# A change to a kernel

A Trainium2 kernel in raw Bass. Each change is traced through the code before it is run; then its result is given, and at the end why.

## The inputs

From the reference program:

~~~python
kernel_name = 'mk_sandwich_d1_jaxref_r8_2dea79'
~~~

The reference program's inputs, by name, type and shape:

~~~text
L0_attn_x: float32 [8, 256, 128]
L0_attn_Wk: float32 [128, 128]
L0_attn_bk: float32 [128]
L0_attn_Wq: float32 [128, 128]
L0_attn_bq: float32 [128]
L0_attn_Wv: float32 [128, 128]
L0_attn_bv: float32 [128]
L0_attn_Wlr: float32 [128, 1]
L0_attn_blr: float32 [1]
L0_attn_W1: float32 [128, 128]
L0_attn_b1: float32 [128]
L0_attn_W2: float32 [128, 128]
L0_attn_b2: float32 [128]
L0_ffn_ln_g: float32 [128]
L0_ffn_ln_b: float32 [128]
L0_ffn_rW: float32 [128, 8]
L0_ffn_rb: float32 [8]
L0_ffn_W1: float32 [8, 128, 256]
L0_ffn_b1: float32 [8, 256]
L0_ffn_W2: float32 [8, 256, 128]
L0_ffn_b2: float32 [8, 128]
~~~

## The kernel

This version passes the check below. Parts that the changes do not touch are left out, as marked.

~~~python
from contextlib import ExitStack
import concourse.bass as bass
from concourse import mybir
ALU = mybir.AluOpType
ACT = mybir.ActivationFunctionType
AX_X = mybir.AxisListType.X
F32 = mybir.dt.float32
F32R = mybir.dt.float32r
ENG = mybir.EngineType
P = 128
BLOCK = 512
LN_EPS = 1e-5
LR = 0.01
WD = 0.01
MAX_ALR = 0.1
ADAM_EPS = 1e-8
def widths(D, E, HF):
    packs = []
    for names in ((("Wk", D), ("Wv", D), ("W1", D), ("Wlr", D), ("blr", 1), ("vectors", 7 + E * HF // D)),
                  (("W2", D), ("W2T", D), ("Wq", D), ("rW", E), ("rb", E), ("b2", D))):
        pack, first = {}, 0
        for name, width in names:
            pack[name] = (first, width)
            first += width
        packs.append((pack, first))
    return packs
def memory_and_experts(nc, x, early, late, fW1, fW2, out):
    B, S, D = x.shape
    E, H, HF = fW1.shape
    N = B * S
    T = N // P
    NB = N // BLOCK
    TB = BLOCK // P
    C = HF // P
    assert D == P and H == P and T == NB * TB
    UNITS = NB * E * C
    UB = E * C
    PIECES = 4
    GRAD_SCALE = 2.0 * MAX_ALR / D
    x_v = x.rearrange("b s d -> (b s) d").rearrange("(p t) d -> p t d", p=P)
    out_v = out.rearrange("b s d -> (b s) d").rearrange("(p t) d -> p t d", p=P)
    with ExitStack() as ctx:
        def sb(name, shape, dt=F32):
            return ctx.enter_context(nc.sbuf_tensor(name, shape, dt))
        def sem(name):
            return ctx.enter_context(nc.semaphore(name))
        bank = [ctx.enter_context(nc.psum_tensor(f"bank{i}", [P, BLOCK], F32)) for i in range(8)]
        x_tok = sb("x_tok", [P, T, D])
        xn_tok = sb("xn_tok", [P, T, D])
        x1_tok = xn_tok
# ... lines 51 to 73 left out
        w_pad = qT[:].rearrange("p (t d) -> p t d", d=P)
        z_hi = sb("z_hi", [P, N], F32R)
        z_lo = sb("z_lo", [P, N], F32R)
        wT = sb("wT", [P, N], F32R)
# ... lines 78 to 83 left out
        def buffers(*tensors):
            return [tensor[:, i * BLOCK:(i + 1) * BLOCK] for tensor in tensors for i in range(NB)]
        g_buf = buffers(sig1, h1T, k_tok[:].rearrange("p t d -> p (t d)"))
        t_buf = buffers(s1, sig2)
        G_RING, T_RING, SPLIT_RING = len(g_buf), len(t_buf), 5
        oT = s2
        y_tok = xnT[:].rearrange("p (t d) -> p t d", d=D)
        hi_buf = [sb(f"hi_buf{i}", [P, BLOCK], F32R) for i in range(SPLIT_RING)]
        lo_buf = [sb(f"lo_buf{i}", [P, BLOCK], F32R) for i in range(SPLIT_RING)]
        ident = sb("ident", [P, P])
# ... lines 94 to 96 left out
        def part(pack, at, name):
            first, width = at[name]
            return pack[:, first:first + width]
        wk_sb, wv_sb, w1_sb, wlr_b, blr_b, cols = (part(early_sb, early_at, n) for n in early_at)
        w2_sb, w2T_sb, wq_sb, rw_sb, rb_b, b2_stack = (part(late_sb, late_at, n) for n in late_at)
# ... lines 102 to 105 left out
        gbs = sb("gbs", [P, 2])
        gb_tmp = sb("gb_tmp", [P, 2])
        bn = sb("bn", [P, 2])
        b2_hi = sb("b2_hi", [P, H], F32R)
        b2_lo = sb("b2_lo", [P, H], F32R)
        stats = sb("stats", [P, T, 6])
        LX, LR_, L1, LZ, LY = range(5)
        mv = sb("mv", [P, 5, T, 2])
        vpe = sb("vpe", [P, 5, T])
        rstd = sb("rstd", [P, 5, T])
        shift = sb("shift", [P, 2, T])
        minus_half = sb("minus_half", [P, TB])
# ... lines 118 to 120 left out
        w_hi = sb("w_hi", [P, T, E], F32R)
# ... lines 122 to 124 left out
        out_done = sem("out_done")
        zeroed, ident_ready, half_ready, table_ready, ramp_ready, wpad_zero = (sem(n) for n in (
            "zeroed", "ident_ready", "half_ready", "table_ready", "ramp_ready", "wpad_zero"))
        sel_ready, fw_hi_done, fw_lo_done, b2hi_done, b2lo_done = (sem(n) for n in (
            "sel_ready", "fw_hi_done", "fw_lo_done", "b2hi_done", "b2lo_done"))
        dve_step = sem("dve_step")
        vpe_ready = [sem(f"vpe_ready{i}") for i in range(5)]
        rstd_ready = [sem(f"rstd_ready{i}") for i in range(5)]
# ... lines 133 to 142 left out
        rz1_mm, rsig1_ready, rh1_done, rz2_mm, rsig2_ready, r_done, r_tr = (sem(n) for n in (
            "rz1_mm", "rsig1_ready", "rh1_done", "rz2_mm", "rsig2_ready", "r_done", "r_tr"))
# ... lines 145 to 147 left out
        lg_mm, lg_shift, ex_ready, w_ready, w_tr, wT_ready = (sem(n) for n in (
            "lg_mm", "lg_shift", "ex_ready", "w_ready", "w_tr", "wT_ready"))
        rs1_done, rs2_done, shift_ready, lg_read, dp_done = (sem(n) for n in (
            "rs1_done", "rs2_done", "shift_ready", "lg_read", "dp_done"))
        h_mm, g_done, wb_mm, t_done, hi_done, lo_done, y_mm = (sem(n) for n in (
            "h_mm", "g_done", "wb_mm", "t_done", "hi_done", "lo_done", "y_mm"))
        oT_ready, o_tr, y_ready, yn_done = (sem(n) for n in (
            "oT_ready", "o_tr", "y_ready", "yn_done"))
        TURNS = [("x", 0), ("x", 1), ("x", 2)]
        for w in range(NB + 1):
            TURNS += [turn for turn in (("dz2", w - 1), ("k", w), ("h1", w), ("dz1", w - 1), ("x", w + 3))
                      if 0 <= turn[1] < NB]
        def turn(kind, b):
            return TURNS.index((kind, b))
        WARM_UP = 24
        KEEP = (8, 10, 8, 34, 2, 2, 0, 6)
        Y_TR, Y_STATS, Y_NORM = 1, 2, 5
        ROUTER, EXP, ROUTE, ROUTE_STEPS, W_TR = (3, 0, 0), (3, 1, 1), (5, 3, 3), (5, 4, 4), 10
        R_TR, NORM_R, RESIDUAL, NORM_Z, Z_TR, Z_LOW = 3, 5, 8, 11, 13, 14
        RZ1, RZ2 = (0, 1, 2, 0), (3, 5, 6, 2)
        H_AHEAD, WB_AHEAD, T_AHEAD, HI_AHEAD, LO_AHEAD = 10, 5, 4, 4, 3
        def tiles(b):
            return range(TB * b, TB * b + TB)
        def cut(tensor, b):
            return tensor[:, b * BLOCK:(b + 1) * BLOCK]
        def tok(tensor, b):
            return tensor[:, TB * b:TB * b + TB, :]
        def col(i):
            return cols[:, i:i + 1]
        def bank3(i):
            return bank[i][:].rearrange("p (t d) -> p t d", d=P)
        block = ctx.enter_context(nc.Block())
        @block.sync
        def _(sp):
            def load_x(b):
                sp.dma_start(tok(x_tok, b), tok(x_v, b)).then_inc(x_in[b], 16)
            load_x(0)
            sp.dma_start(early_sb[:], early).then_inc(early_in, 16)
            load_x(1)
            load_x(2)
            sp.dma_start(late_sb[:], late).then_inc(late_in, 16)
            load_x(3)
            sp.dma_start(fW_raw[:].rearrange("p (e f) -> p e f", f=HF),
                         fW1.rearrange("e h f -> h e f")).then_inc(fw1_in, 16)
            sp.wait_ge(fw_lo_done, PIECES)
            sp.dma_start(fW_raw[:].rearrange("p (e h) -> p e h", h=H),
                         fW2.rearrange("e (c f) h -> f (e c) h", f=P)).then_inc(fw2_in, 16)
            for b in range(NB):
                sp.wait_ge(yn_done, b + 1)
                sp.dma_start(tok(out_v, b), tok(x1_tok, b)).then_inc(out_done, 16)
            sp.wait_ge(out_done, 16 * NB)
        @block.gpsimd
        def _(pool):
            pool.memset(ident[:], 0.0).then_inc(zeroed, 1)
            pool.wait_ge(zeroed, 1)
            pool.affine_select(out=ident[:], in_=ident[:], compare_op=ALU.not_equal, fill=1.0, base=0,
                               pattern=[[-1, P]], channel_multiplier=1).then_inc(ident_ready, 1)
            pool.memset(minus_half[:], -0.5).then_inc(half_ready, 1)
            pool.wait_ge(half_ready, 1)
            def rsqrt(ln, b):
                pool.wait_ge(vpe_ready[ln], b + 1)
                pool.tensor_tensor(rstd[:, ln, TB * b:TB * b + TB], vpe[:, ln, TB * b:TB * b + TB],
                                   minus_half[:], ALU.pow).then_inc(rstd_ready[ln], 1)
            rsqrt(LX, 0)
            rsqrt(LX, 1)
            rsqrt(LX, 2)
            rsqrt(LX, 3)
            pool.iota(ramp[:], pattern=[[0, TB], [-1, E]], base=E, channel_multiplier=0,
                      allow_small_or_imprecise_dtypes=True).then_inc(ramp_ready, 1)
            def split_weights(layer, piece, loaded, hi, lo):
                if piece == 0:
                    pool.wait_ge(loaded, 16)
                s = slice(piece * E * HF // PIECES, (piece + 1) * E * HF // PIECES)
                pool.tensor_scalar(hi[:, s], fW_raw[:, s], 1.0, 0.0, ALU.mult, ALU.add).then_inc(fw_hi_done, 1)
                pool.wait_ge(fw_hi_done, layer * PIECES + piece + 1)
                pool.tensor_tensor(lo[:, s], fW_raw[:, s], hi[:, s].bitcast(F32),
                                   ALU.subtract).then_inc(fw_lo_done, 1)
            pieces = [(0, piece, fw1_in, fW1_hi, fW1_lo) for piece in range(PIECES)]
            pieces += [(1, piece, fw2_in, fW2_hi, fW2_lo) for piece in range(PIECES)]
            split_weights(*pieces[0])
            for w in range(NB):
                pool.wait_ge(h1_done, w + 1)
                pool.wait_ge(vT_ready, w + 1)
                pool.tensor_tensor(cut(hvT, w), cut(h1T, w), cut(vT, w), ALU.subtract).then_inc(hv_done, 1)
                split_weights(*pieces[w + 1])
                pool.wait_ge(u2_done, w + 1)
                pool.tensor_tensor(cut(d2T, w), cut(s2, w), cut(u2T, w), ALU.subtract).then_inc(d2_done, 1)
                pool.wait_ge(u1_done, w + 1)
                pool.tensor_tensor(cut(d1T, w), cut(s1, w), cut(u1T, w), ALU.subtract).then_inc(d1_done, 1)
            for piece in pieces[NB + 1:]:
                split_weights(*piece)
            pool.wait_ge(ident_ready, 1)
            pool.tensor_tensor(sel[:], ident[:, 0:E], ident[:, E:2 * E], ALU.add).then_inc(sel_ready, 1)
            pool.wait_ge(late_in, 16)
            pool.tensor_scalar(b2_hi[:], b2_stack, 1.0, 0.0, ALU.mult, ALU.add).then_inc(b2hi_done, 1)
            pool.wait_ge(b2hi_done, 1)
            pool.tensor_tensor(b2_lo[:], b2_stack, b2_hi[:].bitcast(F32),
                               ALU.subtract).then_inc(b2lo_done, 1)
            def clear_w(b):
                pool.wait_ge(rh1_done, b + 1)
                pool.memset(w_pad[:, TB * b:TB * b + TB, :], 0.0).then_inc(wpad_zero, 1)
            clear_w(0)
            clear_w(1)
# ... lines 251 to 254 left out
            clear_w(3)
            rsqrt(LR_, 1)
            def lo(n):
                pool.wait_ge(hi_done, n + 1)
                pool.tensor_tensor(lo_buf[n % SPLIT_RING][:], t_buf[n % T_RING], hi_buf[n % SPLIT_RING][:].bitcast(F32),
                                   ALU.subtract).then_inc(lo_done, 1)
            lo(0)
            lo(1)
# ... lines 263 to 275 left out
                        if i == RESIDUAL + 2:
                            rsqrt(LZ, j + 2)
                            rsqrt(L1, j + 2)
            rsqrt(LY, NB - 1)
        @block.tensor
        def _(pe):
            def mm(out_, lhsT, rhs, start=True, stop=True):
                return pe.matmul(out_, lhsT, rhs, start=start, stop=stop)
            def transposed(kind, b, pieces):
                n = turn(kind, b)
                if n:
                    pe.wait_ge(tr_out, n)
                for i in range(TB):
                    last = pe.transpose(bank[7][:, i * P:(i + 1) * P], pieces(i), ident[:])
                last.then_inc(tr_mm, 1)
            def feature_major_x(b):
                pe.wait_ge(xn_ready, b + 1)
                transposed("x", b, lambda i: xn_tok[:, TB * b + i, :])
            def token_major(kind, source, b, ready):
                pe.wait_ge(ready, b + 1)
                transposed(kind, b, lambda i: source[:, b * BLOCK + i * P:b * BLOCK + (i + 1) * P])
            def k_product(b):
                pe.wait_ge(tr_out, turn("x", b) + 1)
                if b:
                    pe.wait_ge(kT_ready, b)
                mm(bank[1][:], wk_sb, cut(xnT, b)).then_inc(k_mm, 1)
            def q_product(b):
                pe.wait_ge(late_in, 16)
                if b:
                    pe.wait_ge(qT_ready, b)
                else:
                    pe.wait_ge(kT_ready, NB)
                mm(bank[1][:], wq_sb, cut(xnT, b)).then_inc(q_mm, 1)
            def v_product(b):
                if b:
                    pe.wait_ge(alr_ready, b)
                mm(bank[2][:], wv_sb, cut(xnT, b)).then_inc(v_mm, 1)
            def alr_product(b):
                pe.wait_ge(vT_ready, b + 1)
                mm(bank[2][:], wlr_b, cut(xnT, b)).then_inc(alr_mm, 1)
            def z1_product(b):
                pe.wait_ge(kT_ready, b + 1)
                if b:
                    pe.wait_ge(sig1_ready, b)
                    pe.wait_ge(s1_done, b)
                mm(bank[3][:], w1_sb, cut(kT, b)).then_inc(z1_mm, 1)
# ... lines 322 to 329 left out
            def dh1_product(b):
                pe.wait_ge(dz2_done, b + 1)
                if b:
                    pe.wait_ge(dh1_done, b)
                mm(bank[6][:], w2T_sb, cut(dz2T, b)).then_inc(dh1_mm, 1)
            def gradient(into, left, right, b, kind, done):
                pe.wait_ge(tr_out, turn(kind, b) + 1)
                for t in tiles(b):
                    last = mm(into, left[:, t, :], right[:, t, :], start=(t == 0), stop=(t == T - 1))
                if b == NB - 1:
                    last.then_inc(done, 1)
            def keep_clock(scratch, count):
                for _ in range(count):
                    pe.transpose(bank[scratch][:, 0:P], ident[:], ident[:])
# ... lines 344 to 418 left out
            def logits(b):
                pe.wait_ge(zT_ready, b + 1)
                pe.wait_ge(x1_ready, b + 1)
                for i, t in enumerate(tiles(b)):
                    last = mm(bank[4][:, i * E:(i + 1) * E], zT[:, t * P:(t + 1) * P], rw_sb)
                last.then_inc(lg_mm, 1)
# ... lines 425 to 449 left out
            logits(0)
            def product3(into, w_hi, w_lo, a_hi, a_lo, start, stop):
                mm(into, w_hi, a_hi, start=start, stop=False)
                mm(into, w_lo, a_hi, start=False, stop=False)
                return mm(into, w_hi, a_lo, start=False, stop=stop)
            def weights(n):
                j, i = divmod(n, UB)
                e = i // C
                pe.wait_ge(wT_ready, j + 1)
                if n >= 2 * C:
                    pe.wait_ge(t_done, n - C)
                mm(bank[2 + e % 2][:], sel[:, e:e + 1].to_broadcast([P, P]), cut(wT, j)).then_inc(wb_mm, 1)
            def hidden(n):
                j, i = divmod(n, UB)
# ... lines 464 to 469 left out
                product3(bank[n % 2][:], fW1_hi[:, s], fW1_lo[:, s], cut(z_hi, j), cut(z_lo, j),
                         True, True).then_inc(h_mm, 1)
            def output(n):
                i = n % UB
                s = slice(i * H, (i + 1) * H)
                pe.wait_ge(lo_done, n + 1)
                product3(bank[6][:], fW2_hi[:, s], fW2_lo[:, s], hi_buf[n % SPLIT_RING][:], lo_buf[n % SPLIT_RING][:],
                         False, i == UB - 1).then_inc(y_mm, 1)
            def bias_term(j):
                if j:
                    pe.wait_ge(oT_ready, j)
                mm(bank[6][:], b2_hi[:], cut(wT, j), start=True, stop=False)
                mm(bank[6][:], b2_lo[:], cut(wT, j), start=False, stop=False)
            def final_transpose(b):
                pe.wait_ge(oT_ready, b + 1)
                pe.wait_ge(wT_ready, min(b + 2, NB))
                if b == NB - 1:
                    pe.wait_ge(y_ready, b)
                for i in range(TB):
                    last = pe.transpose(bank[5][:, i * P:(i + 1) * P],
                                        oT[:, b * BLOCK + i * P:b * BLOCK + (i + 1) * P], ident[:])
                last.then_inc(o_tr, 1)
            pe.wait_ge(fw_lo_done, 2 * PIECES)
            pe.wait_ge(rs1_done, NB)
# ... lines 494 to 502 left out
            pe.wait_ge(sel_ready, 1)
            pe.wait_ge(b2lo_done, 1)
            pe.wait_ge(rs2_done, NB)
            weights(0)
# ... lines 507 to 533 left out
                    if i == Z_TR + 1 and j + 2 < NB:
                        logits(j + 2)
            final_transpose(NB - 1)
        @block.scalar
        def _(act):
            def copy(dst, src, s, **kw):
                act.activation(dst, src, ACT.Identity, **kw).then_inc(s, 1)
            def sigmoid(b, product, source, into, bias, s):
                act.wait_ge(product, b + 1)
                act.activation(cut(into, b), source[:], ACT.Sigmoid, bias=bias).then_inc(s, 1)
            def transposed(kind, b, into):
                n = turn(kind, b)
                act.wait_ge(tr_mm, n + 1)
                act.activation(into, bank3(7), ACT.Identity).then_inc(tr_out, 1)
            def xnT_out(b):
                transposed("x", b, cut(xnT, b).rearrange("p (t d) -> p t d", d=P))
            def kT_out(b):
                act.wait_ge(k_mm, b + 1)
                copy(cut(kT, b), bank[1][:], kT_ready, bias=col(BK))
            def sig1_out(b):
                sigmoid(b, z1_mm, bank[3], sig1, col(B1), sig1_ready)
            def vT_out(b):
                act.wait_ge(v_mm, b + 1)
                copy(cut(vT, b), bank[2][:], vT_ready, bias=col(BV))
            def qT_out(b):
                act.wait_ge(q_mm, b + 1)
                copy(cut(qT, b), bank[1][:], qT_ready, bias=col(BQ))
            def alr_out(b):
                sigmoid(b, alr_mm, bank[2], alrT, blr_b, alr_ready)
            act.wait_ge(half_ready, 1)
            act.activation(gb_tmp[:, 0:1], minus_half[:, 0:1], ACT.Sigmoid).then_inc(table_ready, 1)
            xnT_out(0)
            act.wait_ge(early_in, 16)
            kT_out(0)
            xnT_out(1)
# ... lines 569 to 599 left out
            def rsig1_out(b):
                if b == 0:
                    act.wait_ge(bn_ready, 1)
                    act.wait_ge(dz1_done, NB)
                sigmoid(b, rz1_mm, bank[RZ1[b]], r_sig1, bn[:, 0:1], rsig1_ready)
            def rsig2_out(b):
                sigmoid(b, rz2_mm, bank[RZ2[b]], r_sig2, bn[:, 1:2], rsig2_ready)
            def zT_out(b):
                act.wait_ge(zt_tr, b + 1)
                copy(cut(zT, b), bank[7][:], zT_ready, scale=col(G), bias=col(BB))
                copy(cut(z_hi, b), bank[7][:], zhi_done, scale=col(G), bias=col(BB))
            def exponentials(b):
                act.wait_ge(lg_shift, b + 1)
                act.activation(tok(ex, b), tok(lg, b), ACT.Exp).then_inc(ex_ready, 1)
            def wT_out(b):
                act.wait_ge(w_tr, b + 1)
                copy(cut(wT, b), bank[5][:], wT_ready)
# ... lines 617 to 626 left out
            def gelu(n):
                act.wait_ge(h_mm, n + 1)
                if n >= G_RING:
                    act.wait_ge(t_done, n - G_RING + 1)
                act.activation(g_buf[n % G_RING], bank[n % 2][:], ACT.Gelu,
                               bias=col(FB1 + n % UB)).then_inc(g_done, 1)
            def hi(n):
                act.wait_ge(t_done, n + 1)
                if n >= SPLIT_RING:
                    act.wait_ge(y_mm, n - SPLIT_RING + 1)
                copy(hi_buf[n % SPLIT_RING][:], t_buf[n % T_RING], hi_done)
            for n in range(6):
# ... lines 639 to 648 left out
            for j in range(NB):
                for i in range(UB):
# ... lines 651 to 661 left out
                    if i == W_TR and j + 1 < NB:
                        wT_out(j + 1)
                act.wait_ge(y_mm, (j + 1) * UB)
                act.activation(cut(oT, j), bank[6][:], ACT.Identity).then_inc(oT_ready, 1)
        @block.vector
        def _(dve):
            steps = [0]
            def link(ins):
                steps[0] += 1
                count = steps[0]
                ins.then_inc(dve_step, 1)
                yield
                dve.wait_ge(dve_step, count)
            def run(*pieces):
                pieces = list(pieces)
                while pieces:
                    pieces = [p for p in pieces if next(p, "end") != "end"]
            def advance(pieces, count):
                for _ in range(count):
                    next(pieces, None)
            def span(b):
                return slice(TB * b, TB * b + TB)
            def statistics(ln, b, source):
                for i, t in enumerate(tiles(b)):
                    last = dve.bn_stats(stats[:, t, :], source(i, t))
                yield from link(last)
                for t in tiles(b):
                    last = dve.bn_aggr(mv[:, ln, t, :], stats[:, t, :])
                yield from link(last)
            def plus_eps(ln, b):
                dve.tensor_scalar(vpe[:, ln, span(b)], mv[:, ln, span(b), 1], LN_EPS, None,
                                  ALU.add).then_inc(vpe_ready[ln], 1)
            def normalise(ln, b, into, source, scale):
                for t in tiles(b):
                    last = dve.tensor_scalar(into[:, t, :], source[:, t, :], mv[:, ln, t, 0:1],
                                             scale[:, t:t + 1], ALU.subtract, ALU.mult)
                return last
            def x_stats(b):
                dve.wait_ge(x_in[b], 16)
                run(statistics(LX, b, lambda i, t: x_tok[:, t, :]))
                plus_eps(LX, b)
            def x_norm(b):
                dve.wait_ge(rstd_ready[LX], b + 1)
                normalise(LX, b, xn_tok, x_tok, rstd[:, LX, :]).then_inc(xn_ready, 1)
            def layer1(b):
                dve.wait_ge(sig1_ready, b + 1)
                dve.scalar_tensor_tensor(out=cut(s1, b), in0=bank[3][:], scalar=col(B1),
                                         in1=cut(sig1, b), op0=ALU.add, op1=ALU.mult).then_inc(s1_done, 1)
                dve.wait_ge(s1_done, b + 1)
                dve.tensor_tensor(cut(h1T, b), cut(s1, b), cut(kT, b), ALU.add).then_inc(h1_done, 1)
            def layer1_slope(b):
                dve.scalar_tensor_tensor(out=cut(u1T, b), in0=cut(s1, b), scalar=1.0, in1=cut(sig1, b),
                                         op0=ALU.subtract, op1=ALU.mult).then_inc(u1_done, 1)
            def layer2(b):
                dve.wait_ge(sig2_ready, b + 1)
                dve.scalar_tensor_tensor(out=cut(s2, b), in0=bank[5][:], scalar=col(B2),
                                         in1=cut(sig2, b), op0=ALU.add, op1=ALU.mult).then_inc(s2_done, 1)
                dve.wait_ge(s2_done, b + 1)
                dve.scalar_tensor_tensor(out=cut(u2T, b), in0=cut(s2, b), scalar=1.0, in1=cut(sig2, b),
                                         op0=ALU.subtract, op1=ALU.mult).then_inc(u2_done, 1)
                dve.wait_ge(hv_done, b + 1)
                dve.tensor_tensor(cut(hvT, b), cut(s2, b), cut(hvT, b), ALU.add).then_inc(e_done, 1)
                dve.wait_ge(e_done, b + 1)
                dve.wait_ge(alr_ready, b + 1)
                dve.scalar_tensor_tensor(out=cut(dpT, b), in0=cut(hvT, b), scalar=GRAD_SCALE,
                                         in1=cut(alrT, b), op0=ALU.mult, op1=ALU.mult).then_inc(dp_done, 1)
                dve.wait_ge(dp_done, b + 1)
                dve.wait_ge(d2_done, b + 1)
# ... lines 730 to 732 left out
            def layer1_back(b):
                dve.wait_ge(dh1_mm, b + 1)
                dve.tensor_tensor(cut(dh1T, b), bank[6][:], cut(dpT, b), ALU.add).then_inc(dh1_done, 1)
                dve.wait_ge(dh1_done, b + 1)
                dve.wait_ge(d1_done, b + 1)
# ... lines 738 to 776 left out
            def retrieve1(b):
                dve.wait_ge(rsig1_ready, b + 1)
                dve.scalar_tensor_tensor(out=cut(r_sig1, b), in0=bank[RZ1[b]][:], scalar=bn[:, 0:1],
                                         in1=cut(r_sig1, b), op0=ALU.add, op1=ALU.mult).then_inc(rs1_done, 1)
                dve.wait_ge(rs1_done, b + 1)
                dve.wait_ge(qT_ready, b + 1)
                dve.tensor_tensor(cut(r_h1T, b), cut(r_sig1, b), cut(qT, b), ALU.add).then_inc(rh1_done, 1)
            def retrieve2(b):
                dve.wait_ge(rsig2_ready, b + 1)
                dve.scalar_tensor_tensor(out=cut(r_sig2, b), in0=bank[RZ2[b]][:], scalar=bn[:, 1:2],
                                         in1=cut(r_sig2, b), op0=ALU.add, op1=ALU.mult).then_inc(rs2_done, 1)
                dve.wait_ge(rs2_done, b + 1)
                dve.tensor_tensor(cut(rT, b), cut(r_sig2, b), cut(r_h1T, b), ALU.add).then_inc(r_done, 1)
            def norm_r(b):
                dve.wait_ge(r_tr, b + 1)
                yield from statistics(LR_, b, lambda i, t: bank[4][:, i * P:(i + 1) * P])
                plus_eps(LR_, b)
            def residual(b):
                dve.wait_ge(rstd_ready[LR_], b + 1)
                for i, t in enumerate(tiles(b)):
                    last = dve.scalar_tensor_tensor(out=x1_tok[:, t, :], in0=bank[4][:, i * P:(i + 1) * P],
                                                    scalar=rstd[:, LR_, t:t + 1], in1=x_tok[:, t, :],
                                                    op0=ALU.mult, op1=ALU.add)
                last.then_inc(x1_ready, 1)
                dve.tensor_tensor(shift[:, 0, span(b)], mv[:, LR_, span(b), 0], rstd[:, LR_, span(b)],
                                  ALU.mult).then_inc(shift_ready, 1)
                yield
                dve.wait_ge(x1_ready, b + 1)
                yield from statistics(L1, b, lambda i, t: x1_tok[:, t, :])
                dve.tensor_scalar(vpe[:, LZ, span(b)], mv[:, L1, span(b), 1], 1.0 + LN_EPS, LN_EPS * LN_EPS,
                                  ALU.mult, ALU.add).then_inc(vpe_ready[LZ], 1)
                plus_eps(L1, b)
            def norm_z(b):
                dve.wait_ge(rstd_ready[LZ], b + 1)
                normalise(L1, b, zt_tok, x1_tok, rstd[:, LZ, :]).then_inc(zt_ready, 1)
            def z_low(b):
                dve.wait_ge(zhi_done, b + 1)
                dve.tensor_tensor(cut(z_lo, b), cut(zT, b), cut(z_hi, b).bitcast(F32),
                                  ALU.subtract).then_inc(zlo_done, 1)
            def wide(v):
                return v.unsqueeze(2).to_broadcast([P, TB, E])
            def small(i, b):
                return red[:, i, span(b)]
            MX, SM, RS, M1, F1, M2, F2, DN = range(8)
            def first_largest(b, source, most, rank, onehot):
                yield from link(dve.tensor_reduce(small(most, b), source, AX_X, ALU.max))
                yield from link(dve.tensor_tensor(tok(eq, b), source, wide(small(most, b)), ALU.is_equal))
# ... lines 824 to 827 left out
            def shift_logits(b):
                if b == 0:
                    dve.wait_ge(ramp_ready, 1)
                dve.wait_ge(lg_mm, b + 1)
                dve.tensor_tensor(tok(lg, b), bank[4][:, 0:TB * E].rearrange("p (t e) -> p t e", e=E),
                                  rb_b.unsqueeze(1).to_broadcast([P, TB, E]), ALU.add).then_inc(lg_read, 1)
                yield
                dve.wait_ge(lg_read, b + 1)
                yield from link(dve.tensor_reduce(small(MX, b), tok(lg, b), AX_X, ALU.max))
                dve.tensor_tensor(tok(lg, b), tok(lg, b), wide(small(MX, b)),
                                  ALU.subtract).then_inc(lg_shift, 1)
            def route(b):
                dve.wait_ge(ex_ready, b + 1)
                yield from link(dve.tensor_reduce(small(SM, b), tok(ex, b), AX_X, ALU.add))
                yield from link(dve.reciprocal(small(RS, b), small(SM, b)))
                yield from link(dve.tensor_tensor(tok(pr, b), tok(ex, b), wide(small(RS, b)), ALU.mult))
                yield from first_largest(b, tok(pr, b), M1, F1, oh1)
                yield from link(dve.scalar_tensor_tensor(out=tok(ex, b), in0=tok(oh1, b), scalar=-2.0,
                                                         in1=tok(pr, b), op0=ALU.mult, op1=ALU.add))
                yield from first_largest(b, tok(ex, b), M2, F2, oh2)
                dve.tensor_tensor(tok(oh1, b), tok(oh1, b), tok(oh2, b), ALU.add)
                yield from link(dve.tensor_tensor(small(DN, b), small(M1, b), small(M2, b), ALU.add))
                dve.tensor_tensor(tok(oh1, b), tok(oh1, b), tok(pr, b), ALU.mult)
                yield from link(dve.tensor_scalar(small(DN, b), small(DN, b), 1e-8, None, ALU.max))
                yield from link(dve.reciprocal(small(RS, b), small(DN, b)))
                yield from link(dve.tensor_tensor(tok(pr, b), tok(oh1, b), wide(small(RS, b)), ALU.mult))
                yield from link(dve.tensor_copy(tok(w_hi, b), tok(pr, b)))
                dve.wait_ge(wpad_zero, b + 1)
                dve.tensor_copy(w_pad[:, TB * b:TB * b + TB, 0:E], tok(w_hi, b).bitcast(F32))
                dve.tensor_tensor(w_pad[:, TB * b:TB * b + TB, E:2 * E], tok(pr, b),
                                  tok(w_hi, b).bitcast(F32), ALU.subtract).then_inc(w_ready, 1)
            def weigh(n):
                dve.wait_ge(g_done, n + 1)
                if n % C == 0:
                    dve.wait_ge(wb_mm, n // C + 1)
                if n >= T_RING:
                    dve.wait_ge(lo_done, n - T_RING + 1)
                dve.tensor_tensor(t_buf[n % T_RING], g_buf[n % G_RING], bank[2 + n // C % 2][:],
                                  ALU.mult).then_inc(t_done, 1)
            def y_stats(b):
                dve.wait_ge(o_tr, b + 1)
                dve.wait_ge(rstd_ready[L1], b + 1)
                for i, t in enumerate(tiles(b)):
                    last = dve.scalar_tensor_tensor(out=y_tok[:, t, :], in0=x1_tok[:, t, :],
                                                    scalar=rstd[:, L1, t:t + 1],
                                                    in1=bank[5][:, i * P:(i + 1) * P],
                                                    op0=ALU.mult, op1=ALU.add)
                last.then_inc(y_ready, 1)
                yield
                dve.wait_ge(y_ready, b + 1)
                yield from statistics(LY, b, lambda i, t: y_tok[:, t, :])
                plus_eps(LY, b)
            def y_norm(b):
                dve.wait_ge(rstd_ready[LY], b + 1)
                dve.wait_ge(shift_ready, b + 1)
                yield from link(dve.scalar_tensor_tensor(out=shift[:, 1, span(b)], in0=mv[:, LY, span(b), 0],
                                                         scalar=-1.0, in1=rstd[:, LY, span(b)],
                                                         op0=ALU.mult, op1=ALU.mult))
                yield from link(dve.tensor_tensor(shift[:, 1, span(b)], shift[:, 1, span(b)],
                                                  shift[:, 0, span(b)], ALU.subtract))
                for t in tiles(b):
                    last = dve.tensor_scalar(y_tok[:, t, :], y_tok[:, t, :], rstd[:, LY, t:t + 1],
                                             shift[:, 1, t:t + 1], ALU.mult, ALU.add)
                yield from link(last)
                dve.tensor_tensor(tok(x1_tok, b), tok(x1_tok, b), tok(y_tok, b), ALU.add).then_inc(yn_done, 1)
            retrieve1(0)
            retrieve1(1)
            retrieve2(0)
# ... lines 896 to 903 left out
            run(shift_logits(0))
            retrieve2(3)
            run(route(0))
            run(norm_r(1))
            x1 = residual(1)
            weigh(0)
            weigh(1)
# ... lines 911 to 915 left out
            for j in range(NB):
# ... lines 917 to 919 left out
                for i in range(UB):
                    n = j * UB + i
                    if n + T_AHEAD < UNITS:
                        weigh(n + T_AHEAD)
                    if j:
                        if i >= Y_STATS:
                            advance(result_stats, 2)
                        if i >= Y_NORM:
                            advance(result, 2)
                    if j == 0 and i == 0:
# ... lines 930 to 938 left out
                            run(routing)
                    if j + 2 < NB:
                        if i >= NORM_R:
                            advance(r_stats, 2)
                        if i >= RESIDUAL:
                            advance(x1, 2)
                        if i == NORM_Z:
                            norm_z(j + 2)
                        if i == Z_LOW:
                            z_low(j + 2)
            run(y_stats(NB - 1))
            run(y_norm(NB - 1))
_OUTS = [((8, 256, 128), 'float32')]
def kernel(**inputs):
    import numpy as _np
    import concourse.bacc as _bacc
    from concourse import mybir as _mybir
    from concourse.bass_utils import run_bass_kernel_spmd as _run
    a = {name[3:]: _np.asarray(value) for name, value in inputs.items()}
    E, D, HF = a["ffn_W1"].shape
    vectors = [a[f"attn_{n}"] for n in ("bk", "bq", "bv", "b1", "b2")] + [a["ffn_ln_g"], a["ffn_ln_b"]]
    parts = {
        "Wk": a["attn_Wk"], "Wv": a["attn_Wv"], "W1": a["attn_W1"],
        "Wlr": _np.broadcast_to(a["attn_Wlr"], (D, D)), "blr": _np.broadcast_to(a["attn_blr"], (D, 1)),
        "vectors": _np.stack(vectors + list(a["ffn_b1"].reshape(-1, D)), axis=1),
        "W2": a["attn_W2"], "W2T": a["attn_W2"].T, "Wq": a["attn_Wq"], "rW": a["ffn_rW"],
        "rb": _np.broadcast_to(a["ffn_rb"], (D, E)),
        "b2": _np.concatenate([a["ffn_b2"], a["ffn_b2"], _np.zeros((D - 2 * E, D), a["ffn_b2"].dtype)]),
    }
    early, late = (_np.concatenate([parts[n] for n in at], axis=1) for at, _ in widths(D, E, HF))
    nc = _bacc.Bacc("TRN2", target_bir_lowering=False, num_devices=1)
    arrays, args = {}, []
    for name, value in (("x", a["attn_x"]), ("early", early), ("late", late), ("fW1", a["ffn_W1"]),
                        ("fW2", a["ffn_W2"])):
        value = _np.ascontiguousarray(value)
        arrays[f"in_{name}_dram"] = value
        args.append(nc.dram_tensor(f"in_{name}_dram", value.shape, _mybir.dt.from_np(value.dtype),
                                   kind="ExternalInput").ap())
    for i, (shape, dtype) in enumerate(_OUTS):
        dt = _mybir.dt.from_np(_np.dtype(dtype))
        args.append(nc.dram_tensor(f"out_{i}_dram", shape, dt, kind="ExternalOutput").ap())
    memory_and_experts(nc, *args)
    r = _run(nc, [arrays], core_ids=[0])
    return r.results[0]["out_0_dram"]
~~~

## The check

Each version is built for the chip and then run in the instruction-level simulator with its race detector on. The run must end, and the outputs must be finite and agree with the reference within bounds. A version can fail by a data race, a semaphore race, a deadlock, NaN or inf, wrong values, a read of memory that it has not written, or a refusal by the build. The simulator fills memory that was never written with NaN and refuses most reads of bytes that still belong to an earlier tile.

## Change 1, to the kernel above

~~~diff
--- before.py
+++ after.py
@@ -35,6 +35,7 @@
     assert D == P and H == P and T == NB * TB
     UNITS = NB * E * C
     UB = E * C
+    THIRD = 32
     PIECES = 4
     GRAD_SCALE = 2.0 * MAX_ALR / D
     x_v = x.rearrange("b s d -> (b s) d").rearrange("(p t) d -> p t d", p=P)
@@ -106,8 +107,7 @@
         gbs = sb("gbs", [P, 2])
         gb_tmp = sb("gb_tmp", [P, 2])
         bn = sb("bn", [P, 2])
-        b2_hi = sb("b2_hi", [P, H], F32R)
-        b2_lo = sb("b2_lo", [P, H], F32R)
+        b2_parts = sb("b2_parts", [P, H], F32R)
         stats = sb("stats", [P, T, 6])
         LX, LR_, L1, LZ, LY = range(5)
         mv = sb("mv", [P, 5, T, 2])
@@ -151,12 +151,16 @@
             "rs1_done", "rs2_done", "shift_ready", "lg_read", "dp_done"))
         h_mm, g_done, wb_mm, t_done, hi_done, lo_done, y_mm = (sem(n) for n in (
             "h_mm", "g_done", "wb_mm", "t_done", "hi_done", "lo_done", "y_mm"))
-        oT_ready, o_tr, y_ready, yn_done = (sem(n) for n in (
-            "oT_ready", "o_tr", "y_ready", "yn_done"))
+        lo_dve_done, oT_ready, o_tr, y_ready, yn_done = (sem(n) for n in (
+            "lo_dve_done", "oT_ready", "o_tr", "y_ready", "yn_done"))
         TURNS = [("x", 0), ("x", 1), ("x", 2)]
         for w in range(NB + 1):
             TURNS += [turn for turn in (("dz2", w - 1), ("k", w), ("h1", w), ("dz1", w - 1), ("x", w + 3))
                       if 0 <= turn[1] < NB]
+        PARTS = [(TB * b, TB) for b in range(NB - 1)] + [(T - TB, TB // 2), (T - TB // 2, TB // 2)]
+        O_BANK = [5] * NB + [4]
+        def part_tiles(q):
+            return slice(PARTS[q][0], sum(PARTS[q]))
         def turn(kind, b):
             return TURNS.index((kind, b))
         WARM_UP = 24
@@ -165,6 +169,7 @@
         ROUTER, EXP, ROUTE, ROUTE_STEPS, W_TR = (3, 0, 0), (3, 1, 1), (5, 3, 3), (5, 4, 4), 10
         R_TR, NORM_R, RESIDUAL, NORM_Z, Z_TR, Z_LOW = 3, 5, 8, 11, 13, 14
         RZ1, RZ2 = (0, 1, 2, 0), (3, 5, 6, 2)
+        LO_ON_DVE = range(UNITS - 7, UNITS, 2)
         H_AHEAD, WB_AHEAD, T_AHEAD, HI_AHEAD, LO_AHEAD = 10, 5, 4, 4, 3
         def tiles(b):
             return range(TB * b, TB * b + TB)
@@ -192,10 +197,10 @@
             sp.wait_ge(fw_lo_done, PIECES)
             sp.dma_start(fW_raw[:].rearrange("p (e h) -> p e h", h=H),
                          fW2.rearrange("e (c f) h -> f (e c) h", f=P)).then_inc(fw2_in, 16)
-            for b in range(NB):
-                sp.wait_ge(yn_done, b + 1)
-                sp.dma_start(tok(out_v, b), tok(x1_tok, b)).then_inc(out_done, 16)
-            sp.wait_ge(out_done, 16 * NB)
+            for q in range(len(PARTS)):
+                sp.wait_ge(yn_done, q + 1)
+                sp.dma_start(out_v[:, part_tiles(q), :], x1_tok[:, part_tiles(q), :]).then_inc(out_done, 16)
+            sp.wait_ge(out_done, 16 * len(PARTS))
         @block.gpsimd
         def _(pool):
             pool.memset(ident[:], 0.0).then_inc(zeroed, 1)
@@ -204,10 +209,12 @@
                                pattern=[[-1, P]], channel_multiplier=1).then_inc(ident_ready, 1)
             pool.memset(minus_half[:], -0.5).then_inc(half_ready, 1)
             pool.wait_ge(half_ready, 1)
-            def rsqrt(ln, b):
+            def rsqrt(ln, b, where=None):
+                where = where or slice(TB * b, TB * b + TB)
                 pool.wait_ge(vpe_ready[ln], b + 1)
-                pool.tensor_tensor(rstd[:, ln, TB * b:TB * b + TB], vpe[:, ln, TB * b:TB * b + TB],
-                                   minus_half[:], ALU.pow).then_inc(rstd_ready[ln], 1)
+                pool.tensor_tensor(rstd[:, ln, where], vpe[:, ln, where],
+                                   minus_half[:, 0:where.stop - where.start],
+                                   ALU.pow).then_inc(rstd_ready[ln], 1)
             rsqrt(LX, 0)
             rsqrt(LX, 1)
             rsqrt(LX, 2)
@@ -239,10 +246,7 @@
             pool.wait_ge(ident_ready, 1)
             pool.tensor_tensor(sel[:], ident[:, 0:E], ident[:, E:2 * E], ALU.add).then_inc(sel_ready, 1)
             pool.wait_ge(late_in, 16)
-            pool.tensor_scalar(b2_hi[:], b2_stack, 1.0, 0.0, ALU.mult, ALU.add).then_inc(b2hi_done, 1)
-            pool.wait_ge(b2hi_done, 1)
-            pool.tensor_tensor(b2_lo[:], b2_stack, b2_hi[:].bitcast(F32),
-                               ALU.subtract).then_inc(b2lo_done, 1)
+            pool.tensor_scalar(b2_parts[:], b2_stack, 1.0, 0.0, ALU.mult, ALU.add).then_inc(b2hi_done, 1)
             def clear_w(b):
                 pool.wait_ge(rh1_done, b + 1)
                 pool.memset(w_pad[:, TB * b:TB * b + TB, :], 0.0).then_inc(wpad_zero, 1)
@@ -255,6 +259,8 @@
             clear_w(3)
             rsqrt(LR_, 1)
             def lo(n):
+                if n in LO_ON_DVE:
+                    return
                 pool.wait_ge(hi_done, n + 1)
                 pool.tensor_tensor(lo_buf[n % SPLIT_RING][:], t_buf[n % T_RING], hi_buf[n % SPLIT_RING][:].bitcast(F32),
                                    ALU.subtract).then_inc(lo_done, 1)
@@ -276,7 +282,8 @@
                         if i == RESIDUAL + 2:
                             rsqrt(LZ, j + 2)
                             rsqrt(L1, j + 2)
-            rsqrt(LY, NB - 1)
+            for q in (NB - 1, NB):
+                rsqrt(LY, q, part_tiles(q))
         @block.tensor
         def _(pe):
             def mm(out_, lhsT, rhs, start=True, stop=True):
@@ -472,22 +479,25 @@
             def output(n):
                 i = n % UB
                 s = slice(i * H, (i + 1) * H)
-                pe.wait_ge(lo_done, n + 1)
+                if n in LO_ON_DVE:
+                    pe.wait_ge(lo_dve_done, LO_ON_DVE.index(n) + 1)
+                else:
+                    pe.wait_ge(lo_done, n + 1 - sum(m < n for m in LO_ON_DVE))
                 product3(bank[6][:], fW2_hi[:, s], fW2_lo[:, s], hi_buf[n % SPLIT_RING][:], lo_buf[n % SPLIT_RING][:],
                          False, i == UB - 1).then_inc(y_mm, 1)
             def bias_term(j):
                 if j:
                     pe.wait_ge(oT_ready, j)
-                mm(bank[6][:], b2_hi[:], cut(wT, j), start=True, stop=False)
-                mm(bank[6][:], b2_lo[:], cut(wT, j), start=False, stop=False)
-            def final_transpose(b):
-                pe.wait_ge(oT_ready, b + 1)
-                pe.wait_ge(wT_ready, min(b + 2, NB))
-                if b == NB - 1:
-                    pe.wait_ge(y_ready, b)
-                for i in range(TB):
-                    last = pe.transpose(bank[5][:, i * P:(i + 1) * P],
-                                        oT[:, b * BLOCK + i * P:b * BLOCK + (i + 1) * P], ident[:])
+                mm(bank[6][:], b2_parts[:], cut(wT, j), start=True, stop=False)
+            def final_transpose(q):
+                pe.wait_ge(oT_ready, q + 1)
+                pe.wait_ge(wT_ready, min(q + 2, NB))
+                if q == NB - 1:
+                    pe.wait_ge(y_ready, q)
+                first, count = PARTS[q]
+                for i in range(count):
+                    last = pe.transpose(bank[O_BANK[q]][:, i * P:(i + 1) * P],
+                                        oT[:, (first + i) * P:(first + i + 1) * P], ident[:])
                 last.then_inc(o_tr, 1)
             pe.wait_ge(fw_lo_done, 2 * PIECES)
             pe.wait_ge(rs1_done, NB)
@@ -534,6 +544,7 @@
                     if i == Z_TR + 1 and j + 2 < NB:
                         logits(j + 2)
             final_transpose(NB - 1)
+            final_transpose(NB)
         @block.scalar
         def _(act):
             def copy(dst, src, s, **kw):
@@ -662,7 +673,11 @@
                     if i == W_TR and j + 1 < NB:
                         wT_out(j + 1)
                 act.wait_ge(y_mm, (j + 1) * UB)
-                act.activation(cut(oT, j), bank[6][:], ACT.Identity).then_inc(oT_ready, 1)
+                for q in ([j] if j + 1 < NB else [j, j + 1]):
+                    first, count = PARTS[q]
+                    act.activation(oT[:, first * P:(first + count) * P],
+                                   bank[6][:, (first % TB) * P:(first % TB + count) * P],
+                                   ACT.Identity).then_inc(oT_ready, 1)
         @block.vector
         def _(dve):
             steps = [0]
@@ -681,15 +696,15 @@
                     next(pieces, None)
             def span(b):
                 return slice(TB * b, TB * b + TB)
-            def statistics(ln, b, source):
-                for i, t in enumerate(tiles(b)):
+            def statistics(ln, where, source):
+                for i, t in enumerate(where):
                     last = dve.bn_stats(stats[:, t, :], source(i, t))
                 yield from link(last)
-                for t in tiles(b):
+                for t in where:
                     last = dve.bn_aggr(mv[:, ln, t, :], stats[:, t, :])
                 yield from link(last)
-            def plus_eps(ln, b):
-                dve.tensor_scalar(vpe[:, ln, span(b)], mv[:, ln, span(b), 1], LN_EPS, None,
+            def plus_eps(ln, where):
+                dve.tensor_scalar(vpe[:, ln, where], mv[:, ln, where, 1], LN_EPS, None,
                                   ALU.add).then_inc(vpe_ready[ln], 1)
             def normalise(ln, b, into, source, scale):
                 for t in tiles(b):
@@ -698,8 +713,8 @@
                 return last
             def x_stats(b):
                 dve.wait_ge(x_in[b], 16)
-                run(statistics(LX, b, lambda i, t: x_tok[:, t, :]))
-                plus_eps(LX, b)
+                run(statistics(LX, tiles(b), lambda i, t: x_tok[:, t, :]))
+                plus_eps(LX, span(b))
             def x_norm(b):
                 dve.wait_ge(rstd_ready[LX], b + 1)
                 normalise(LX, b, xn_tok, x_tok, rstd[:, LX, :]).then_inc(xn_ready, 1)
@@ -789,8 +804,8 @@
                 dve.tensor_tensor(cut(rT, b), cut(r_sig2, b), cut(r_h1T, b), ALU.add).then_inc(r_done, 1)
             def norm_r(b):
                 dve.wait_ge(r_tr, b + 1)
-                yield from statistics(LR_, b, lambda i, t: bank[4][:, i * P:(i + 1) * P])
-                plus_eps(LR_, b)
+                yield from statistics(LR_, tiles(b), lambda i, t: bank[4][:, i * P:(i + 1) * P])
+                plus_eps(LR_, span(b))
             def residual(b):
                 dve.wait_ge(rstd_ready[LR_], b + 1)
                 for i, t in enumerate(tiles(b)):
@@ -802,10 +817,10 @@
                                   ALU.mult).then_inc(shift_ready, 1)
                 yield
                 dve.wait_ge(x1_ready, b + 1)
-                yield from statistics(L1, b, lambda i, t: x1_tok[:, t, :])
+                yield from statistics(L1, tiles(b), lambda i, t: x1_tok[:, t, :])
                 dve.tensor_scalar(vpe[:, LZ, span(b)], mv[:, L1, span(b), 1], 1.0 + LN_EPS, LN_EPS * LN_EPS,
                                   ALU.mult, ALU.add).then_inc(vpe_ready[LZ], 1)
-                plus_eps(L1, b)
+                plus_eps(L1, span(b))
             def norm_z(b):
                 dve.wait_ge(rstd_ready[LZ], b + 1)
                 normalise(L1, b, zt_tok, x1_tok, rstd[:, LZ, :]).then_inc(zt_ready, 1)
@@ -854,6 +869,7 @@
                 yield from link(dve.tensor_copy(tok(w_hi, b), tok(pr, b)))
                 dve.wait_ge(wpad_zero, b + 1)
                 dve.tensor_copy(w_pad[:, TB * b:TB * b + TB, 0:E], tok(w_hi, b).bitcast(F32))
+                dve.tensor_copy(w_pad[:, TB * b:TB * b + TB, THIRD:THIRD + E], tok(w_hi, b).bitcast(F32))
                 dve.tensor_tensor(w_pad[:, TB * b:TB * b + TB, E:2 * E], tok(pr, b),
                                   tok(w_hi, b).bitcast(F32), ALU.subtract).then_inc(w_ready, 1)
             def weigh(n):
@@ -864,32 +880,40 @@
                     dve.wait_ge(lo_done, n - T_RING + 1)
                 dve.tensor_tensor(t_buf[n % T_RING], g_buf[n % G_RING], bank[2 + n // C % 2][:],
                                   ALU.mult).then_inc(t_done, 1)
-            def y_stats(b):
-                dve.wait_ge(o_tr, b + 1)
-                dve.wait_ge(rstd_ready[L1], b + 1)
-                for i, t in enumerate(tiles(b)):
+            def lo(n):
+                dve.wait_ge(hi_done, n + 1)
+                dve.tensor_tensor(lo_buf[n % SPLIT_RING][:], t_buf[n % T_RING],
+                                  hi_buf[n % SPLIT_RING][:].bitcast(F32), ALU.subtract).then_inc(lo_dve_done, 1)
+            def y_stats(q):
+                first, count = PARTS[q]
+                where = range(first, first + count)
+                dve.wait_ge(o_tr, q + 1)
+                dve.wait_ge(rstd_ready[L1], first // TB + 1)
+                for i, t in enumerate(where):
                     last = dve.scalar_tensor_tensor(out=y_tok[:, t, :], in0=x1_tok[:, t, :],
                                                     scalar=rstd[:, L1, t:t + 1],
-                                                    in1=bank[5][:, i * P:(i + 1) * P],
+                                                    in1=bank[O_BANK[q]][:, i * P:(i + 1) * P],
                                                     op0=ALU.mult, op1=ALU.add)
                 last.then_inc(y_ready, 1)
                 yield
-                dve.wait_ge(y_ready, b + 1)
-                yield from statistics(LY, b, lambda i, t: y_tok[:, t, :])
-                plus_eps(LY, b)
-            def y_norm(b):
-                dve.wait_ge(rstd_ready[LY], b + 1)
-                dve.wait_ge(shift_ready, b + 1)
-                yield from link(dve.scalar_tensor_tensor(out=shift[:, 1, span(b)], in0=mv[:, LY, span(b), 0],
-                                                         scalar=-1.0, in1=rstd[:, LY, span(b)],
+                dve.wait_ge(y_ready, q + 1)
+                yield from statistics(LY, where, lambda i, t: y_tok[:, t, :])
+                plus_eps(LY, part_tiles(q))
+            def y_norm(q):
+                where = part_tiles(q)
+                dve.wait_ge(rstd_ready[LY], q + 1)
+                dve.wait_ge(shift_ready, where.start // TB + 1)
+                yield from link(dve.scalar_tensor_tensor(out=shift[:, 1, where], in0=mv[:, LY, where, 0],
+                                                         scalar=-1.0, in1=rstd[:, LY, where],
                                                          op0=ALU.mult, op1=ALU.mult))
-                yield from link(dve.tensor_tensor(shift[:, 1, span(b)], shift[:, 1, span(b)],
-                                                  shift[:, 0, span(b)], ALU.subtract))
-                for t in tiles(b):
+                yield from link(dve.tensor_tensor(shift[:, 1, where], shift[:, 1, where],
+                                                  shift[:, 0, where], ALU.subtract))
+                for t in range(where.start, where.stop):
                     last = dve.tensor_scalar(y_tok[:, t, :], y_tok[:, t, :], rstd[:, LY, t:t + 1],
                                              shift[:, 1, t:t + 1], ALU.mult, ALU.add)
                 yield from link(last)
-                dve.tensor_tensor(tok(x1_tok, b), tok(x1_tok, b), tok(y_tok, b), ALU.add).then_inc(yn_done, 1)
+                dve.tensor_tensor(x1_tok[:, where, :], x1_tok[:, where, :], y_tok[:, where, :],
+                                  ALU.add).then_inc(yn_done, 1)
             retrieve1(0)
             retrieve1(1)
             retrieve2(0)
@@ -904,6 +928,10 @@
             run(shift_logits(0))
             retrieve2(3)
             run(route(0))
+            dve.wait_ge(b2hi_done, 1)
+            low = slice(THIRD, 2 * THIRD)
+            dve.tensor_tensor(b2_parts[low, :], b2_stack[low, :], b2_parts[low, :].bitcast(F32),
+                              ALU.subtract).then_inc(b2lo_done, 1)
             run(norm_r(1))
             x1 = residual(1)
             weigh(0)
@@ -921,9 +949,11 @@
                     n = j * UB + i
                     if n + T_AHEAD < UNITS:
                         weigh(n + T_AHEAD)
+                    if n + LO_AHEAD in LO_ON_DVE:
+                        lo(n + LO_AHEAD)
                     if j:
                         if i >= Y_STATS:
-                            advance(result_stats, 2)
+                            advance(result_stats, 1)
                         if i >= Y_NORM:
                             advance(result, 2)
                     if j == 0 and i == 0:
@@ -939,15 +969,15 @@
                             run(routing)
                     if j + 2 < NB:
                         if i >= NORM_R:
-                            advance(r_stats, 2)
+                            advance(r_stats, 1)
                         if i >= RESIDUAL:
-                            advance(x1, 2)
+                            advance(x1, 1)
                         if i == NORM_Z:
                             norm_z(j + 2)
                         if i == Z_LOW:
                             z_low(j + 2)
-            run(y_stats(NB - 1))
-            run(y_norm(NB - 1))
+            run(y_stats(NB - 1), y_stats(NB))
+            run(y_norm(NB - 1), y_norm(NB))
 _OUTS = [((8, 256, 128), 'float32')]
 def kernel(**inputs):
     import numpy as _np
@@ -963,7 +993,8 @@
         "vectors": _np.stack(vectors + list(a["ffn_b1"].reshape(-1, D)), axis=1),
         "W2": a["attn_W2"], "W2T": a["attn_W2"].T, "Wq": a["attn_Wq"], "rW": a["ffn_rW"],
         "rb": _np.broadcast_to(a["ffn_rb"], (D, E)),
-        "b2": _np.concatenate([a["ffn_b2"], a["ffn_b2"], _np.zeros((D - 2 * E, D), a["ffn_b2"].dtype)]),
+        "b2": _np.concatenate([a["ffn_b2"], a["ffn_b2"], _np.zeros((32 - 2 * E, D), a["ffn_b2"].dtype),
+                               a["ffn_b2"], _np.zeros((D - 32 - E, D), a["ffn_b2"].dtype)]),
     }
     early, late = (_np.concatenate([parts[n] for n in at], axis=1) for at, _ in widths(D, E, HF))
     nc = _bacc.Bacc("TRN2", target_bir_lowering=False, num_devices=1)
~~~

### Trace

1. Hunks in order.
 - `THIRD = 32`: a row offset.
 - `b2_hi`/`b2_lo` become one `b2_parts` [P, H] F32R tensor.
 - New semaphore `lo_dve_done`.
 - `PARTS`, `O_BANK`, `part_tiles`: five output pieces, the last one in bank 4.
 - `LO_ON_DVE`: four unit numbers.
 - SP: five output DMAs on `yn_done`, `out_done`.
 - Pool: `rsqrt` takes a slice; the bias low subtraction leaves; `lo` skips four units; two last LY rsqrts.
 - PE: `output` picks its semaphore; `bias_term` has one matmul; `final_transpose` goes by part, called with NB too.
 - ACT: the last `oT` copy is in two halves of bank 6.
 - DVE: `statistics`/`plus_eps` take ranges; third `w_pad` copy; `lo`; `y_stats`/`y_norm` by part; b2 subtraction on partitions 32:64; three advances go from 2 to 1; the tail is interleaved.
 - Host: the `b2` stack layout.

2. Sizes. The output is 8×256×128, so N = 2048, T = 16, NB = 4, TB = 4. `PARTS` = (0,4),(4,4),(8,4),(12,2),(14,2), and `O_BANK` = 5,5,5,5,4. `part_tiles(3)` = 12:14 and `part_tiles(4)` = 14:16. G_RING = 12, T_RING = 8, SPLIT_RING = 5. UB = E * C = 8 · 2 = 16; constants up to `Z_TR + 1` = 14 need at least 15. SBUF shrinks by 512 bytes per partition.

3. Bias arithmetic. Host rows: b2 at 0:E, b2 at E:2E, zeros to 32, b2 at 32:32+E, then zeros; the heights sum to D. Pool writes rounded b2 in all rows. DVE replaces rows 32:64 with `b2_stack - b2_parts`, which is the low part. `w_pad` columns hold w_hi, w_lo and, at 32:32+E, w_hi again. The matmul gives w_hi·b2_hi + w_lo·b2_hi + w_hi·b2_lo; only the tiny low·low term is lost. Does the new row of `wT` disturb `weights`? `sel` is `ident[:, 0:E] + ident[:, E:2 * E]`, so rows 32 and up carry zero. The gate broadcast stays as it was.

4. Ordering of `b2_parts`. Pool: `pool.wait_ge(late_in, 16)`, write, `b2hi_done`. DVE: `dve.wait_ge(b2hi_done, 1)`, then the in-place subtraction, which increments `b2lo_done`. PE: `pe.wait_ge(b2lo_done, 1)` before any `bias_term`. Both SBUF inputs start at partition 32, so they share a quadrant, and the Trainium skill's hang for two inputs in different quadrants does not arise. Can the new wait hang DVE? Pool's b2 write stands before `clear_w(0)`, whose `wpad_zero` the preceding `run(route(0))` already needed. So Pool has issued it by then, with no dependence on later DVE work. PE reaches its wait after `logits(0)`, which is what route(0) needed from the printed PE code. No cycle is visible.

5. Third copy into `w_pad`. It stands after `dve.wait_ge(wpad_zero, b + 1)` and before the subtraction that increments `w_ready`. Its source `w_hi` was linked by the preceding `yield from link(...)`. DVE is a strict FIFO whose next op starts only once the pipe empties, by the Trainium skill, so the later increment covers the earlier copy. The columns 32:32+E and E:2E are disjoint because the host's `32 - 2 * E` must be nonnegative.

6. `lo` on two engines. For UNITS = 64: `LO_ON_DVE` = 57, 59, 61, 63. Pool now ends with `lo_done` = 60. Does `weigh` still wait for a reachable and correct count? The last `weigh(63)` waits `lo_done` ≥ 56, meaning units 0 to 55, all on Pool. Nothing skipped is below 57, so the count still means the unit it names.
 PE `output(58)`: 59 − 1 = 58 Pool units, namely 0..56 and 58. `output(62)`: 63 − 3 = 60. `output(63)`: `lo_dve_done` ≥ 4. Each semaphore has one incrementing engine, and the counts are exact.

7. Buffers of the DVE `lo`. `hi(n)` waits `y_mm` ≥ n − 4, so `output(n-5)` has read both split slots; DVE waits `hi_done` ≥ n+1 and inherits that. `t_buf` of units 57 and up is never overwritten again, since 57 + 8 > 63. PE's wait on `lo_dve_done` covers the ACT write of `hi_buf` as well.

8. Can DVE block in `lo`? At n = 54 it issues weigh(58), then lo(57), waiting `hi_done` ≥ 58. hi(57) needs `t_done` 58, given by weigh(57) at n = 53, and `y_mm` ≥ 53, i.e. output(52), whose low part is on Pool. At n = 60, lo(63) needs hi(63): `t_done` 64 (weigh(63) at n = 59) and `y_mm` ≥ 59, i.e. output(58), behind lo(57), issued at n = 54. gelu's ring wait looks eleven units back or more. `weights(n)` looks C units back. The chain goes backward only. The lines of `hidden` are left out and not guessed.

9. Halved advances. `y_stats` needs four `next` calls: at i = 2, 3, 4, 5. At i = 5 the statistics advance stands before `advance(result, 2)`, so `plus_eps` is issued before `y_norm` waits `rstd_ready[LY]`. `norm_r` needs three: i = 5, 6, 7, finished before RESIDUAL = 8. `residual` needs four: i = 8, 9, 10, 11, and at i = 11 the advance precedes `norm_z`. Is there a cycle with Pool? Pool at i = 10 sits in `rsqrt(LZ, j + 2)` until DVE's i = 11. DVE up to i = 11 needs weigh(base+15), i.e. `lo_done` ≥ base+8; Pool, before its i = 10, has issued lo through base+12. For LR_ at i = 7 and LY at i = 5 the exact Pool trip is in lines left out. But DVE already waited on LY at i = 5 before its LR_ epsilon, so their order on Pool need not change. `logits` at 14 waits `x1_ready`, issued at 8. Every generator ends before its consumer.
 The shared `stats` tiles stay apart: LY uses block j−1, the others use j+2 in turn.

10. Output parts on PE and ACT. ACT q = 3 copies bank 6 columns 0:256 to oT 1536:1792, q = 4 columns 256:512 to 1792:2048; both follow `act.wait_ge(y_mm, (j + 1) * UB)`. `bias_term(j)` waits `oT_ready` ≥ j, unaffected because the extra increment is the fifth. `final_transpose(3)` waits `oT_ready` 4, `y_ready` 3 and writes bank 5. `final_transpose(4)` waits `oT_ready` 5 and writes bank 4.

11. Is bank 4 free without a `y_ready` wait? Its last writer is logits(3), its last reader `shift_logits(3)`, whose `lg_read` precedes route(3) and `w_ready` 4. PE waits `wT_ready` ≥ min(6, 4) = 4, and wT(3) descends from w_ready 4 through the weight transpose. So the read lies before the new write. While DVE reads bank 5 for part 3, PE writes bank 4 and ACT reads bank 6: three banks, no collision.

12. Tail on DVE. Part 3 waits `o_tr` 4, part 4 `o_tr` 5; both wait `rstd_ready[L1]` ≥ 4 (12//4+1, 14//4+1). `vpe_ready[LY]` reaches 4 then 5; Pool's two rsqrts use 12:14 and 14:16 with `minus_half[:, 0:2]`. `y_norm` waits 4 and 5, and `shift_ready` ≥ 4 for both. `link` holds its own count in each generator, so interleaving only enlarges some waits' slack. `yn_done` ends at 5; SP sends five DMAs and waits 80. All sixteen tiles are sent once.

13. Weighing. No step left a fault standing. The riskiest new access is PE's bank 4 write in `final_transpose(NB)`, closed by `pe.wait_ge(wT_ready, min(q + 2, NB))`. Next is the split low-part count, closed by `n + 1 - sum(m < n for m in LO_ON_DVE)`. Residual doubt lies in the Pool and PE loop lines left out. The forecast is a pass.

Verdict before the run: it passes the check (chance of passing: 89 in 100).

### Result

The version passed the check.

## Why change 1 passed

A near version failed with a data race:

~~~text
RaceCondition: Serialization hazard (Pool instruction with Q7 core 0 writing SBUF partitions 32-47 then Pool instruction with Q7 core 2 writing SBUF partitions 32-47): the earlier instruction is Pool instruction #44 and engine Pool is only synchronized with Pool instructions through #43 when the current instruction issues; two Q7 cores both reading, or both writing, the same 16 SBUF partitions at the same time can corrupt data and hang the Pool engine (seen on trn2 hardware). Make the Pool engine wait for the earlier instruction's completion before it issues the current one.
Earlier instruction:
[cut]
~~~

From that version to this one:

~~~diff
--- before.py
+++ after.py
@@ -248,8 +248,4 @@
             pool.wait_ge(late_in, 16)
             pool.tensor_scalar(b2_parts[:], b2_stack, 1.0, 0.0, ALU.mult, ALU.add).then_inc(b2hi_done, 1)
-            pool.wait_ge(b2hi_done, 1)
-            low = slice(THIRD, 2 * THIRD)
-            pool.tensor_tensor(b2_parts[low, :], b2_stack[low, :], b2_parts[low, :].bitcast(F32),
-                               ALU.subtract).then_inc(b2lo_done, 1)
             def clear_w(b):
                 pool.wait_ge(rh1_done, b + 1)
@@ -933,4 +929,8 @@
             retrieve2(3)
             run(route(0))
+            dve.wait_ge(b2hi_done, 1)
+            low = slice(THIRD, 2 * THIRD)
+            dve.tensor_tensor(b2_parts[low, :], b2_stack[low, :], b2_parts[low, :].bitcast(F32),
+                              ALU.subtract).then_inc(b2lo_done, 1)
             run(norm_r(1))
             x1 = residual(1)
~~~

The easiest break is the bias subtraction on partitions 32:64 only. In the near version Pool ran it: `pool.tensor_tensor(b2_parts[low, :], ...)` behind `pool.wait_ge(b2hi_done, 1)`. Cores count from the operand's start partition, so core 0 served partitions 32-47. The next Pool compute, `pool.memset(w_pad[...])` in `clear_w(0)`, has no partition slice, so core 2 serves 32-47. Between them stands only `pool.wait_ge(rh1_done, b + 1)`, which waits for DVE work; nothing on Pool waits for `b2lo_done`.

The message fits: core 0, then core 2, both writing 32-47, with Pool synchronized only through #43. Likely #43 is the `b2_parts` rounding, #44 the subtraction, and the current instruction the memset; the cut listing does not name them.

The deciding rule is the message's: two Q7 cores must not write the same 16 partitions at once, even in different tensors. The Trainium skill adds that consecutive Pool instructions are no barrier between cores.

Here `dve.tensor_tensor(b2_parts[low, :], ...)` does the subtraction, so this core overlap is gone from Pool. `dve.wait_ge(b2hi_done, 1)` orders it after the rounding, and PE's `pe.wait_ge(b2lo_done, 1)` orders the matmul after it. The original kernel subtracted the whole of `b2_lo`, keeping core 2 on 32-47.

The trace in hindsight. The forecast was right. Step 4 decided the moved subtraction: it traced `b2hi_done`, `b2lo_done` and the common start partition 32. It never asked which Q7 cores a 32:64 slice would use on Pool, so the near version's hazard went unseen.

Step 5 is false at "next op starts only once the pipe empties": the Trainium skill says a next op that is not held starts earlier. The increment on the last `w_pad` write still follows in queue order.

Steps 6 and 8 use UNITS = 64, which is NB * E * C = 4 · 8 · 2. Step 8 left `hidden` open, step 9 the Pool trip for LR_ and LY, and step 11 relied on the left-out weight transpose. The pass settles these for the simulator; a chip run is not run.

To carry over. When a Pool operation is narrowed to a slice that starts at partition 32, count its Q7 cores from that start and check that Pool waits for its completion before a neighbouring Pool instruction uses the same partitions with other cores. Otherwise check, as here, that the engine it moves to waits for the producer and signals the consumer.
